# The batch loop of all five engine programs, changed from a runtime loop to Python unrolling

A Trainium2 kernel in raw Bass, reviewed for correctness before it was run.

## The reference

~~~python
import numpy as np
import jax
import jax.numpy as jnp
def _softmax(x, axis=-1):
    return jax.nn.softmax(x, axis=axis)
def _gelu(x):
    return jax.nn.gelu(x, approximate=True)
def _silu(x):
    return jax.nn.silu(x)
def _sigmoid(x):
    return jax.nn.sigmoid(x)
def _layernorm(x, axis=-1, eps=1e-05):
    m = jnp.mean(x, axis=axis, keepdims=True)
    v = jnp.var(x, axis=axis, keepdims=True)
    return (x - m) / jnp.sqrt(v + eps)
def _scatter_add(tgt, idx, src, axis=0):
    return tgt.at[idx].add(src)
def _segment_sum(src, seg, n):
    return jax.ops.segment_sum(src, seg, n)
kernel_name = 'mk_xattn_ffn_d2_seqx_r4_38396b'
def setup_inputs(seed: int=0):
    np.random.seed(seed)
    _w = jnp.asarray
    def _rec_inputs():
        import jax
        import jax.numpy as jnp
        _rk = jax.random.key(seed)
        x = -0.0002928 + 1 * jax.random.normal(jax.random.fold_in(_rk, 1), (64, 128, 256), jnp.float32)
        _lenS = 128 - jax.random.randint(jax.random.fold_in(_rk, 7), (64,), 0, max(1, 128 // 4) + 1, jnp.int32)
        _lenS2 = 128 - jax.random.randint(jax.random.fold_in(_rk, 8), (64,), 0, max(1, 128 // 4) + 1, jnp.int32)
        _ctx_1024P = jax.random.normal(jax.random.fold_in(_rk, 11), (64, 16, 256), jnp.float32)
        _ctx_1024c = jax.random.dirichlet(jax.random.fold_in(_rk, 511), 0.3 * jnp.ones((16,), jnp.float32), (64, 128))
        _ctx_1024t = jnp.einsum('bsk,bkd->bsd', _ctx_1024c, _ctx_1024P)
        _ctx_1024t = _ctx_1024t * jax.lax.rsqrt(jnp.mean(jnp.square(_ctx_1024t)) + 1e-12) * 0.953939
        ctx_1024 = -1.39393e-06 + 0.999914 * (_ctx_1024t + 0.3 * jax.random.normal(jax.random.fold_in(_rk, 611), (64, 128, 256), jnp.float32))
        _validS = jnp.arange(128)[None, :] < _lenS[:, None]
        _validS2 = jnp.arange(128)[None, :] < _lenS2[:, None]
        _causal = jnp.tril(jnp.ones((128, 128), dtype=bool))
        mask_Bx1xSxS2_if1 = jnp.where(jnp.ones((64, 1, 128, 128), dtype=bool), 1, 0).astype(jnp.int32)
        return (x, ctx_1024, _lenS2, mask_Bx1xSxS2_if1)
    x, ctx_1024, _lenS2, mask_Bx1xSxS2_if1 = _rec_inputs()
    def _L0_xattn_setup():
        import jax, jax.numpy as jnp
        import numpy as np
        D_MODEL = 256
        H = 16
        D_K = D_MODEL // H
        NEG_INF = -1000000000.0
        key = jax.random.key(seed)
        ks = jax.random.split(key, 12)
        B, S = (2, 512)
        scale = 1.0 / np.sqrt(D_MODEL)
        inp = {'q': jax.random.normal(ks[0], (B, S, D_MODEL), dtype=jnp.float32), 'k': jax.random.normal(ks[1], (B, S, D_MODEL), dtype=jnp.float32), 'v': jax.random.normal(ks[2], (B, S, D_MODEL), dtype=jnp.float32), 'mask': jnp.ones((B, 1, S, S), dtype=jnp.int32), 'w_q': jax.random.normal(ks[3], (D_MODEL, D_MODEL), dtype=jnp.float32) * scale, 'b_q': jnp.zeros((D_MODEL,), dtype=jnp.float32), 'w_k': jax.random.normal(ks[4], (D_MODEL, D_MODEL), dtype=jnp.float32) * scale, 'b_k': jnp.zeros((D_MODEL,), dtype=jnp.float32), 'w_v': jax.random.normal(ks[5], (D_MODEL, D_MODEL), dtype=jnp.float32) * scale, 'b_v': jnp.zeros((D_MODEL,), dtype=jnp.float32), 'w_o': jax.random.normal(ks[6], (D_MODEL, D_MODEL), dtype=jnp.float32) * scale, 'b_o': jnp.zeros((D_MODEL,), dtype=jnp.float32)}
        return inp
    _L0_xattn_all = _L0_xattn_setup()
    _L0_xattn_in = {k: v for k, v in _L0_xattn_all.items() if k in ('w_q', 'b_q', 'w_k', 'b_k', 'w_v', 'b_v', 'w_o', 'b_o')}
    del _L0_xattn_all
    def _L0_ffn_setup():
        import jax, jax.numpy as jnp
        import numpy as np
        EPS = 1e-05
        def _quantize(W):
            gamma = jnp.mean(jnp.abs(W))
            return jnp.clip(jnp.round(W / (gamma + EPS)), -1.0, 1.0)
        key = jax.random.key(seed)
        k_x, k_w1, k_b1, k_w2, k_b2 = jax.random.split(key, 5)
        n_embd = 256
        d_ff = 4 * n_embd
        B, S = (4, 1024)
        bound1 = 1.0 / np.sqrt(n_embd)
        bound2 = 1.0 / np.sqrt(d_ff)
        x = jax.random.normal(k_x, (B, S, n_embd), dtype=jnp.float32)
        W1 = jax.random.uniform(k_w1, (d_ff, n_embd), jnp.float32, -bound1, bound1)
        b1 = jax.random.uniform(k_b1, (d_ff,), jnp.float32, -bound1, bound1)
        W2 = jax.random.uniform(k_w2, (n_embd, d_ff), jnp.float32, -bound2, bound2)
        b2 = jax.random.uniform(k_b2, (n_embd,), jnp.float32, -bound2, bound2)
        return {'x': x, 'W1': W1, 'b1': b1, 'W2': W2, 'b2': b2}
    _L0_ffn_all = _L0_ffn_setup()
    _L0_ffn_in = {k: v for k, v in _L0_ffn_all.items() if k in ('W1', 'b1', 'W2', 'b2')}
    del _L0_ffn_all
    def _L1_xattn_setup():
        import jax, jax.numpy as jnp
        import numpy as np
        import math
        NEG = -1000000.0
        key = jax.random.key(seed)
        ks = jax.random.split(key, 8)
        B, S, D = (4, 512, 256)
        std = 1.0 / math.sqrt(D)
        return {'queries': jax.random.normal(ks[0], (B, S, D), jnp.float32), 'keys': jax.random.normal(ks[1], (B, S, D), jnp.float32), 'values': jax.random.normal(ks[2], (B, S, D), jnp.float32), 'valid_len': jax.random.randint(ks[3], (B,), 1, S, dtype=jnp.int64 if jax.config.jax_enable_x64 else jnp.int32), 'W_q': jax.random.normal(ks[4], (D, D), jnp.float32) * std, 'W_k': jax.random.normal(ks[5], (D, D), jnp.float32) * std, 'W_v': jax.random.normal(ks[6], (D, D), jnp.float32) * std, 'W_o': jax.random.normal(ks[7], (D, D), jnp.float32) * std}
    _L1_xattn_all = _L1_xattn_setup()
    _L1_xattn_in = {k: v for k, v in _L1_xattn_all.items() if k in ('W_q', 'W_k', 'W_v', 'W_o')}
    del _L1_xattn_all
    def _L1_ffn_setup():
        import jax, jax.numpy as jnp
        import numpy as np
        E = 8
        D = 256
        DO = 256
        R = 64
        H = 64
        B, T = (8, 512)
        key = jax.random.key(seed)
        ks = jax.random.split(key, 12)
        s = lambda k, shape, fan: jax.random.normal(k, shape, jnp.float32) / np.sqrt(fan)
        return {'x': jax.random.normal(ks[0], (B, T, D), jnp.float32), 'W_base': s(ks[1], (D, DO), D), 'b_base': jnp.zeros((DO,), jnp.float32), 'Wd1': s(ks[2], (E, D, H), D), 'bd1': jnp.zeros((E, H), jnp.float32), 'Wd2': s(ks[3], (E, H, D), H), 'bd2': jnp.zeros((E, D), jnp.float32), 'Wa_down': s(ks[4], (E, D, R), D), 'ba_down': jnp.zeros((E, R), jnp.float32), 'Wa_up': s(ks[5], (E, R, DO), R), 'ba_up': jnp.zeros((E, DO), jnp.float32)}
    _L1_ffn_all = _L1_ffn_setup()
    _L1_ffn_in = {k: v for k, v in _L1_ffn_all.items() if k in ('W_base', 'b_base', 'Wd1', 'bd1', 'Wd2', 'bd2', 'Wa_down', 'ba_down', 'Wa_up', 'ba_up')}
    del _L1_ffn_all
    return {'x': x, 'ctx_1024': ctx_1024, '_lenS2': _lenS2, 'mask_Bx1xSxS2_if1': mask_Bx1xSxS2_if1, 'L0_xattn_w_q': _L0_xattn_in['w_q'], 'L0_xattn_b_q': _L0_xattn_in['b_q'], 'L0_xattn_w_k': _L0_xattn_in['w_k'], 'L0_xattn_b_k': _L0_xattn_in['b_k'], 'L0_xattn_w_v': _L0_xattn_in['w_v'], 'L0_xattn_b_v': _L0_xattn_in['b_v'], 'L0_xattn_w_o': _L0_xattn_in['w_o'], 'L0_xattn_b_o': _L0_xattn_in['b_o'], 'L0_ffn_W1': _L0_ffn_in['W1'], 'L0_ffn_b1': _L0_ffn_in['b1'], 'L0_ffn_W2': _L0_ffn_in['W2'], 'L0_ffn_b2': _L0_ffn_in['b2'], 'L1_xattn_W_q': _L1_xattn_in['W_q'], 'L1_xattn_W_k': _L1_xattn_in['W_k'], 'L1_xattn_W_v': _L1_xattn_in['W_v'], 'L1_xattn_W_o': _L1_xattn_in['W_o'], 'L1_ffn_W_base': _L1_ffn_in['W_base'], 'L1_ffn_b_base': _L1_ffn_in['b_base'], 'L1_ffn_Wd1': _L1_ffn_in['Wd1'], 'L1_ffn_bd1': _L1_ffn_in['bd1'], 'L1_ffn_Wd2': _L1_ffn_in['Wd2'], 'L1_ffn_bd2': _L1_ffn_in['bd2'], 'L1_ffn_Wa_down': _L1_ffn_in['Wa_down'], 'L1_ffn_ba_down': _L1_ffn_in['ba_down'], 'L1_ffn_Wa_up': _L1_ffn_in['Wa_up'], 'L1_ffn_ba_up': _L1_ffn_in['ba_up']}
def reference(x, ctx_1024, _lenS2, mask_Bx1xSxS2_if1, L0_xattn_w_q, L0_xattn_b_q, L0_xattn_w_k, L0_xattn_b_k, L0_xattn_w_v, L0_xattn_b_v, L0_xattn_w_o, L0_xattn_b_o, L0_ffn_W1, L0_ffn_b1, L0_ffn_W2, L0_ffn_b2, L1_xattn_W_q, L1_xattn_W_k, L1_xattn_W_v, L1_xattn_W_o, L1_ffn_W_base, L1_ffn_b_base, L1_ffn_Wd1, L1_ffn_bd1, L1_ffn_Wd2, L1_ffn_bd2, L1_ffn_Wa_down, L1_ffn_ba_down, L1_ffn_Wa_up, L1_ffn_ba_up):
    import jax
    import jax.numpy as jnp
    def _L0_xattn_ref(q, k, v, mask, w_q, b_q, w_k, b_k, w_v, b_v, w_o, b_o):
        import jax, jax.numpy as jnp
        import numpy as np
        D_MODEL = 256
        H = 16
        D_K = D_MODEL // H
        NEG_INF = -1000000000.0
        B, S, _ = q.shape
        query = q @ w_q + b_q
        key_p = k @ w_k + b_k
        value = v @ w_v + b_v
        def split(x):
            return x.reshape(B, S, H, D_K).transpose(0, 2, 1, 3)
        query, key_p, value = (split(query), split(key_p), split(value))
        scores = jnp.einsum('bhqd,bhkd->bhqk', query, key_p) / jnp.sqrt(jnp.asarray(D_K, dtype=query.dtype))
        scores = jnp.where(mask == 0, NEG_INF, scores)
        attn = jax.nn.softmax(scores, axis=-1)
        out = jnp.einsum('bhqk,bhkd->bhqd', attn, value)
        out = out.transpose(0, 2, 1, 3).reshape(B, S, H * D_K)
        return out @ w_o + b_o
    def _L0_ffn_ref(x, W1, b1, W2, b2):
        import jax, jax.numpy as jnp
        import numpy as np
        EPS = 1e-05
        def _quantize(W):
            gamma = jnp.mean(jnp.abs(W))
            return jnp.clip(jnp.round(W / (gamma + EPS)), -1.0, 1.0)
        Wq1 = _quantize(W1)
        Wq2 = _quantize(W2)
        h = jax.nn.relu(jnp.einsum('bsd,fd->bsf', x, Wq1) + b1)
        out = jnp.einsum('bsf,df->bsd', h, Wq2) + b2
        return out
    def _L1_xattn_ref(queries, keys, values, valid_len, W_q, W_k, W_v, W_o):
        import jax, jax.numpy as jnp
        import numpy as np
        import math
        NEG = -1000000.0
        NUM_HEADS = 16
        B, S, D = queries.shape
        hd = D // NUM_HEADS
        def split_heads(x):
            return x.reshape(B, -1, NUM_HEADS, hd).transpose(0, 2, 1, 3)
        q = split_heads(queries @ W_q.T)
        k = split_heads(keys @ W_k.T)
        v = split_heads(values @ W_v.T)
        scale = 1.0 / math.sqrt(hd)
        scores = jnp.einsum('bhqd,bhkd->bhqk', q, k) * scale
        kpos = jnp.arange(scores.shape[-1])
        pad_mask = kpos[None, None, None, :] >= valid_len[:, None, None, None]
        scores = jnp.where(pad_mask, NEG, scores)
        attn = jax.nn.softmax(scores, axis=-1)
        out = jnp.einsum('bhqk,bhkd->bhqd', attn, v)
        out = out.transpose(0, 2, 1, 3).reshape(B, -1, D)
        return out @ W_o.T
    def _L1_ffn_ref(x, W_base, b_base, Wd1, bd1, Wd2, bd2, Wa_down, ba_down, Wa_up, ba_up):
        import jax, jax.numpy as jnp
        import numpy as np
        E = 8
        D = 256
        DO = 256
        R = 64
        H = 64
        B, T = (8, 512)
        base = jnp.einsum('btd,do->bto', x, W_base) + b_base
        h = jax.nn.relu(jnp.einsum('btd,edh->ebth', x, Wd1) + bd1[:, None, None, :])
        recon = jnp.einsum('ebth,ehd->ebtd', h, Wd2) + bd2[:, None, None, :]
        losses = jnp.mean((recon - x[None]) ** 2, axis=(2, 3))
        idx = jnp.argmin(losses, axis=0)
        a = jax.nn.relu(jnp.einsum('btd,bdr->btr', x, Wa_down[idx]) + ba_down[idx][:, None, :])
        adapter_out = jnp.einsum('btr,bro->bto', a, Wa_up[idx]) + ba_up[idx][:, None, :]
        return base + adapter_out
    x = x + _L0_xattn_ref(_layernorm(x, axis=-1), ctx_1024, ctx_1024, mask_Bx1xSxS2_if1, L0_xattn_w_q, L0_xattn_b_q, L0_xattn_w_k, L0_xattn_b_k, L0_xattn_w_v, L0_xattn_b_v, L0_xattn_w_o, L0_xattn_b_o)
    x = x + _L0_ffn_ref(_layernorm(x, axis=-1), L0_ffn_W1, L0_ffn_b1, L0_ffn_W2, L0_ffn_b2)
    x = x + _L1_xattn_ref(_layernorm(x, axis=-1), ctx_1024, ctx_1024, _lenS2, L1_xattn_W_q, L1_xattn_W_k, L1_xattn_W_v, L1_xattn_W_o)
    x = x + _L1_ffn_ref(_layernorm(x, axis=-1), L1_ffn_W_base, L1_ffn_b_base, L1_ffn_Wd1, L1_ffn_bd1, L1_ffn_Wd2, L1_ffn_bd2, L1_ffn_Wa_down, L1_ffn_ba_down, L1_ffn_Wa_up, L1_ffn_ba_up)
    return x
_drawn_inputs = setup_inputs
def setup_inputs(seed=0):
    import zlib
    import numpy as np
    out = dict(_drawn_inputs(seed))
    spreads = {'L0_xattn_b_q': (0.0, 0.423),
     'L0_xattn_b_k': (0.0, 2.0),
     'L0_xattn_b_v': (0.0, 0.1),
     'L0_xattn_b_o': (0.0, 0.1),
     'L1_ffn_b_base': (0.0, 2.0),
     'L1_ffn_bd1': (0.0, 0.8),
     'L1_ffn_bd2': (0.0, 0.8),
     'L1_ffn_ba_down': (0.0, 2.0),
     'L1_ffn_ba_up': (0.0, 2.0)}
    factors = {'L0_ffn_b1': 8.0,
     'L0_ffn_b2': 183.411,
     'L1_xattn_W_q': 8.0,
     'L1_xattn_W_k': 8.0,
     'L1_xattn_W_v': 8.0,
     'L1_xattn_W_o': 8.0,
     'L1_ffn_W_base': 8.0,
     'L1_ffn_Wd1': 8.0,
     'L1_ffn_Wd2': 8.0,
     'L1_ffn_Wa_down': 8.0,
     'L1_ffn_Wa_up': 8.0}
    for name, (base, spread) in spreads.items():
        noise = np.random.default_rng([zlib.crc32(name.encode()), seed]).standard_normal(out[name].shape)
        drawn = base * np.exp(spread * noise) if base else spread * noise
        out[name] = jnp.asarray(drawn.astype(out[name].dtype))
    for name, factor in factors.items():
        out[name] = (out[name] * factor).astype(out[name].dtype)
    return out
~~~

## The kernel before

This version passed the check below.

Parts that the change does not touch are left out, as marked.

~~~python
from contextlib import ExitStack
import numpy as np
import concourse.bass as bass
from concourse import mybir
F32 = mybir.dt.float32
F16 = mybir.dt.float16
BF16 = mybir.dt.bfloat16
I32 = mybir.dt.int32
U32 = mybir.dt.uint32
ALU = mybir.AluOpType
ACT = mybir.ActivationFunctionType
AX = mybir.AxisListType
RADD = bass.bass_isa.ReduceOp.add
P = 128
B = 64
D = 256
KD = D // P
H = 16
HD = D // H
F = 1024
KF = F // P
E = 8
R = 64
CB = 4
NC = 2
IB = CB * NC
ITERS = B // IB
CT = CB * P
AW = KD * R + D + 1
UNITS = 2 * IB
UH = H // 2
PAIRS = H // 2
EARLY_K = (10, 14)
LAG = 3
EPS = 1e-5
HUGE = 3e38
ROUND = 1.5 * 2.0 ** 23
SCALE = 0.25
FILL = (-4e9, -4e6)
# ... lines 40 to 59 left out
def build(nc, x, ctx_in, lens, mask, wq0, bq0, wk0, bk0, wv0, bv0, wo0, bo0, w1t, b1, w2t, b2,
          wq1, wk1, wv1, wo1, w_base, wd1, bd1, wd2, bd2, adapters, out):
    with ExitStack() as ctx:
        def sb(name, shape, dt):
            return ctx.enter_context(nc.sbuf_tensor(name, shape, dt))
        def pb(name, shape):
            return ctx.enter_context(nc.psum_tensor(name, shape, F32))
        def sem(name):
            return ctx.enter_context(nc.semaphore(name))
# ... lines 69 to 132 left out
        S = [pb(f"psS{k}", [P, 1024]) for k in range(2)]
        T = [pb(f"psT{k}", [P, 512]) for k in range(2)]
        V = pb("psV", [P, 512])
        O = pb("psO", [P, 512])
# ... lines 137 to 189 left out
        STACK_K = 16 * 2 * 4 * 4
        STACK = STACK_K + 16 * 4 * 4
        GATHER = 16 * CB
# ... lines 193 to 212 left out
        WEIGHTS = [(ctx_w[:], rows(src)) for ctx_w, src in (
# ... lines 214 to 218 left out
                    (bd1s[:], bd1.rearrange("(m e) r -> (e r) m", e=2)),
                    (lens_i[:], lens.rearrange("(a n) -> a n", a=1).to_broadcast([P, B]))]
        WEIGHTS += [(wd1s[:, k], wd1[:, P * k:P * k + P, :].rearrange("e p r -> p e r")) for k in range(KD)]
        WEIGHTS += [(bd2s[:, :, k], bd2[:, P * k:P * k + P].rearrange("e p -> p e")) for k in range(KD)]
        WEIGHTS += [(wd2s[R * s:R * s + R, s:E:2, :], wd2[s:E:2].rearrange("e r d -> r e d")) for s in range(2)]
        N_W = len(WEIGHTS)
        N_ZEROS = 3
        block = ctx.enter_context(nc.Block())
        @block.sync
        def _(sp):
            n_ffn = 0
            for dst, src in ((w1_ld.rearrange("p (k f) -> p k f", k=KD), w1t.rearrange("(k p) f -> p k f", p=P)),
                             (w2_ld.rearrange("p (k d) -> p k d", k=KF), w2t.rearrange("(k p) d -> p k d", p=P))):
                sp.dma_start(dst, src).then_inc(ffn_w_loaded, 16)
                n_ffn += 1
            sp.wait_ge(zeros_set, N_ZEROS)
            with nc.allow_non_contiguous_dma(reason="biases, one or a few for each partition, once"):
                for dst, src in WEIGHTS:
                    sp.dma_start(dst, src).then_inc(w_loaded, 16)
            def load(b0):
                sp.dma_start(ctx_ld, cv[:, bass.ds(b0, IB), :]).then_inc(ctx_loaded, 16)
                sp.dma_start(x_ld, xv[:, bass.ds(b0, IB), :]).then_inc(x_loaded, 16)
                sp.dma_start(mask_ld, mv_dram[:, bass.ds(b0, IB), :]).then_inc(mask_loaded, 16)
            def stack(it, l, c, j):
                scores_ready.done(sp, it, UNITS * (l - 1) + 8 * c + 7)
                if j == 0:
                    if l:
                        ffn_ready.done(sp, it, 0)
                    else:
                        recon_ready.past(sp, it, NC * E - 1)
                qk_high.done(sp, it, part_index(l, c, j, KD - 1))
                qk_low.done(sp, it, part_index(l, c, j, KD - 1))
                for quad in range(4):
                    part = quad // 2 if j == 0 else quad % 2
                    src = packed[:, c, j, part].rearrange("p k t -> p (k t)")
                    for r in range(4):
                        if j == 0:
                            sp.dma_start(qst[32 * quad:32 * quad + 32, c, r].rearrange("p k t -> p (k t)"),
                                         src[32 * r:32 * r + 32]).then_inc(stacked[c], 16)
                        else:
                            for s in range(2):
                                row = 32 * quad + HD * s
                                sp.dma_start(kst[row:row + HD, c, r, s].rearrange("p k t -> p (k t)"),
                                             src[32 * r + HD * s:32 * r + HD * s + HD])\
                                    .then_inc(stacked[c], 16)
            load(0)
            stack(-1, 2, 0, 1)
            with sp.Fori(0, ITERS) as it:
                stack(it, 0, 0, 0)
                stack(it, 0, 1, 1)
                stack(it, 0, 1, 0)
                for c in range(NC):
                    stack(it, 1, c, 1)
                for c in range(NC):
                    stack(it, 1, c, 0)
                mixed_ready.done(sp, it, 2 * IB - 1)
                load((it + 1) % ITERS * IB)
                oproj_ready.done(sp, it, 2 * IB - 1)
                up_ready.past(sp, it, NC - 1)
                for c in range(NC):
                    for b in range(CB):
                        expert_found.done(sp, it, c * CB + b)
                        carry(sp, sp_tally)
                        e = sp.value_load(lidx[0:1, c * CB + b, 0:1], min_val=0, max_val=E - 1)
                        sp.dma_start(adapter[c][b], adapters[bass.ds(e, 1)].rearrange("a p n -> p (a n)"))\
                            .then_inc(gathered[c], 16)
                stack(it, 2, 0, 1)
            sp.wait_ge(stacked[0], ITERS * 2 * STACK + (STACK_K + 16))
            for loaded in (ctx_loaded, x_loaded, mask_loaded):
                sp.wait_ge(loaded, 16 * (ITERS + 1))
            sp.wait_ge(stored[0], 16 * (ITERS + 1))
            sp.wait_ge(stored[1], 16 * (ITERS + 1))
        @block.gpsimd
        def _(pool):
            for s in (veps_ready, rstd_ready, bias_added, shifted):
                s.prime(pool)
            nc.gpsimd.memset(ident[:], 0.0).then_inc(consts_set, 1)
            nc.gpsimd.memset(sel[:], 0.0).then_inc(consts_set, 1)
            nc.gpsimd.memset(ones[:], 1.0).then_inc(consts_ready, 1)
            nc.gpsimd.memset(mhalf[:], -0.5).then_inc(consts_ready, 1)
            nc.gpsimd.iota(kpos[:], pattern=[[1, P]], base=0, channel_multiplier=0,
                           allow_small_or_imprecise_dtypes=True).then_inc(consts_ready, 1)
            pool.wait_ge(consts_set, 2)
            nc.gpsimd.affine_select(out=ident[:], in_=ident[:], compare_op=ALU.not_equal, fill=1.0,
                                    base=0, pattern=[[-1, P]], channel_multiplier=1).then_inc(consts_ready, 1)
            nc.gpsimd.memset(sel[:, 0, 0:HD], 1.0).then_inc(consts_ready, 1)
            nc.gpsimd.memset(sel[:, 1, HD:2 * HD], 1.0).then_inc(consts_ready, 1)
            for w in range(2):
                pool.wait_ge(gamma_part, w + 1)
                nc.gpsimd.partition_all_reduce(gam[:, 2 + w:3 + w], gam[:, w:w + 1], P, RADD).then_inc(gamma_sum, 1)
            pool.wait_ge(w_loaded, 16 * N_W)
            pool.wait_ge(consts_ready, 7)
            def rstd_of(it, s, c):
                moments.done(pool, it, (s * NC + c) * CB + CB - 1)
                if s:
                    normed.done(pool, it, ((s - 1) * NC + c) * CB + CB - 1)
                else:
                    normed.past(pool, it, (3 * NC + c) * CB + CB - 1)
                b0 = c * CB
                carry(pool, pool_tally)
                nc.gpsimd.tensor_scalar(veps[:, b0:b0 + CB], mv[:, b0:b0 + CB, 1], EPS, None, ALU.add)\
                    .then_inc(veps_ready.sem, 1)
                veps_ready.done(pool, it, s * NC + c)
                nc.gpsimd.tensor_tensor(rstd[:, b0:b0 + CB], veps[:, b0:b0 + CB], mhalf[:, 0:CB], ALU.pow)\
                    .then_inc(rstd_ready.sem, 1)
            for c in range(NC):
                rstd_of(-1, 4, c)
            with pool.Fori(0, ITERS) as it:
                pool.wait_ge(x_loaded, it * 16 + 16)
                for c in range(NC):
                    pool.wait_ge(stored[c], it * 16 + 16)
                    nc.gpsimd.tensor_tensor(xr[:, c * CB:c * CB + CB, :], x_ld[:, c * CB:c * CB + CB, :],
                                            bob[:].unsqueeze(1).to_broadcast([P, CB, D]), ALU.add)\
                        .then_inc(bias_added.sem, 1)
                for l in range(2):
                    for u in range(UNITS):
                        g = UNITS * l + u
                        max_done.done(pool, it, g)
                        nc.gpsimd.tensor_tensor(sm[:, g % 4], sm[:, g % 4],
                                                mx[:, g % 4].unsqueeze(2).to_broadcast([P, UH, P]),
                                                ALU.subtract).then_inc(shifted.sem, 1)
                    for c in range(NC):
                        rstd_of(it, 2 * l + 1, c)
                    if l == 0:
                        for c in range(NC):
                            normed.done(pool, it, (NC + c) * CB + CB - 1)
                            blk = xr[:, c * CB:c * CB + CB, :]
                            nc.gpsimd.tensor_tensor(blk, blk, b2b[:].unsqueeze(1).to_broadcast([P, CB, D]),
                                                    ALU.add).then_inc(bias_added.sem, 1)
                        for c in range(NC):
                            rstd_of(it, 2, c)
                for c in range(NC):
                    rstd_of(it, 4, c)
        @block.scalar
        def _(act):
            for s in (ctxT_copied, xT_copied, qk_high, exp_done, probsT_copied, mixed_copied, h_relu, hd_relu,
                      squared, a_relu):
                s.prime(act)
            for c in range(NC):
                act.sem_inc(stored[c], 16)
                act.sem_inc(stacked[c], 16)
            act.wait_ge(w_loaded, 16 * N_W)
            def store(it, c):
                y_ready.done(act, it, c)
                act.dma_start(outv[:, bass.ds(it * IB + c * CB, CB), :],
                              xr[:, c * CB:c * CB + CB, :]).then_inc(stored[c], 16)
            def copy_xT(it, s, c):
                xT_ready.done(act, it, s * NC + c)
                if s == 0:
                    up_ready.past(act, it, c)
                elif s == 1:
                    q_ready.done(act, it, c)
                elif s == 2:
                    h_ready.done(act, it, 4 * c + 3)
                else:
# ... lines 374 to 378 left out
                    nc.scalar.activation(xT[c][:].rearrange("p k t -> p (k t)"), S[0][:], ACT.Copy)\
                        .then_inc(xT_copied.sem, 1)
            def high_parts(it, l, c, j):
                (k_ready if j else q_ready).done(act, it, 2 * l + c)
                if j:
                    act.wait_ge(stacked[c], (it * 2 + l) * STACK + 16)
                elif l:
                    ffn_ready.done(act, it, 1)
                src = S[0] if j else S[1]
                for m in range(KD):
                    nc.scalar.activation(packed[:, c, j, 0, m], src[:, m * CT:m * CT + CT], ACT.Identity,
                                         bias=bqk[:, l % 2, j, m:m + 1]).then_inc(qk_high.sem, 1)
            def attention(it, l):
                for t in range(UNITS + 2 + LAG):
                    if l == 0 and t in EARLY_K:
                        high_parts(it, 1, EARLY_K.index(t), 1)
                    if t >= 6 and t % 2 == 0 and (t - 6) // 2 < IB:
                        g = l * IB + (t - 6) // 2
                        mixed_ready.done(act, it, g)
                        oproj_ready.slot(act, it, g, 2)
                        nc.scalar.activation(mixed[:, g % 2], V[:], ACT.Copy).then_inc(mixed_copied.sem, 1)
                    if 2 <= t < UNITS + 2:
                        g = UNITS * l + t - 2
                        shifted.done(act, it, g)
                        nc.scalar.activation(sm[:, g % 4], sm[:, g % 4], ACT.Exp, scale=SCALE)\
                            .then_inc(exp_done.sem, 1)
                    if LAG <= t < UNITS + LAG:
                        u = t - LAG
                        g = UNITS * l + u
                        if g >= 2:
                            mixed_ready.done(act, it, g // 2 - 1)
                        else:
                            mixed_ready.past(act, it, 2 * IB - 1)
                            bound_ready.done(act, it, 0)
                        for q in range(2):
                            probsT_ready.done(act, it, 2 * g + q)
                            nc.scalar.activation(pT[:, u % 2, 4 * q:4 * q + 4].rearrange("p h t -> p (h t)"),
                                                 T[q][:], ACT.Copy).then_inc(probsT_copied.sem, 1)
            def next_keys(it):
                for c in range(NC):
                    ctxT_ready.done(act, it, NC + c)
                    v_ready.done(act, it, 2 * NC - 1)
                    nc.scalar.activation(ctxT[:, c].rearrange("p k t -> p (k t)"), S[c][:], ACT.Copy)\
                        .then_inc(ctxT_copied.sem, 1)
                for c in range(NC):
                    high_parts(it, 2, c, 1)
            next_keys(-1)
            with act.Fori(0, ITERS) as it:
                for l in range(2):
                    for c in range(NC):
                        copy_xT(it, 2 * l, c)
                        high_parts(it, l, c, 0)
                    attention(it, l)
                    if l == 0:
                        for c in range(NC):
                            copy_xT(it, 1, c)
                            for m in range(KF):
                                if m % 2 == 0:
                                    h_ready.done(act, it, (KF * c + m) // 2)
                                    if KF * c + m >= 4:
                                        h_low.done(act, it, (KF * c + m) // 2 - 2)
                                    else:
                                        squared.past(act, it, squared.per - 1)
                                nc.scalar.activation(work[:, m // 2 % 2, m % 2],
                                                     S[(m // 2 + 1) % 2][:, (m % 2) * CT:(m % 2) * CT + CT],
                                                     ACT.Relu, bias=b1s[:, m:m + 1]).then_inc(h_relu.sem, 1)
                for c in range(NC):
                    copy_xT(it, 3, c)
                    scores_ready.done(act, it, 2 * UNITS - 1)
                    for m in range(E // 2):
                        if m % 2 == 0:
                            hd_ready.done(act, it, 2 * c + m // 2)
                        nc.scalar.activation(hd[c][:, m], S[(m // 2 + 1) % 2][:, (m % 2) * CT:(m % 2) * CT + CT],
                                             ACT.Relu, bias=bd1s[:, m:m + 1]).then_inc(hd_relu.sem, 1)
                    if c == 0:
                        loss_ready.past(act, it, NC - 1)
                    for e in range(E):
                        diffed.done(act, it, (E * c + e) * KD + 1)
                        for b in range(CB):
                            blk = work[:, e % 2, :, P * b:P * b + P]
                            k = (c * CB + b) * E + e
                            nc.scalar.activation(blk, blk, ACT.Square, accum_out=acc[:, k:k + 1])\
                                .then_inc(squared.sem, 1)
                next_keys(it)
                for c in range(NC):
                    down_ready.done(act, it, c)
                    if c:
                        up_ready.done(act, it, c - 1)
                    else:
                        up_ready.past(act, it, NC - 1)
                    for b in range(CB):
                        nc.scalar.activation(aT[0:R, P * b:P * b + P], T[c][0:R, P * b:P * b + P], ACT.Relu,
                                             bias=adapter[c][b][0:R, AW - 1:AW]).then_inc(a_relu.sem, 1)
                for c in range(NC):
                    store(it, c)
        @block.vector
        def _(dve):
# ... lines 476 to 580 left out
                        mixed_copied.done(dve, it, g)
                        den = mixed[:, g % 2, 2 * P:4 * P]
                        nc.vector.reciprocal(den, den).then_inc(recip_done.sem, 1)
                        recip_done.done(dve, it, g)
                        nc.vector.tensor_tensor(attT[:, g % 2], attT[:, g % 2], den, ALU.mult)\
                            .then_inc(attT_ready.sem, 1)
                    if b2_ >= 0 and b2_ % 2 == 0 and b2_ // 2 < IB:
                        b = b2_ // 2
                        g = l * IB + b
                        oproj_ready.done(dve, it, g)
                        if l == 0:
                            bias_added.done(dve, it, b // CB)
                        nc.vector.tensor_tensor(xr[:, b], O[:, 0:D], xr[:, b], ALU.add).then_inc(att_added.sem, 1)
                    if b3_ >= 0 and b3_ % 2 == 0 and b3_ // 2 < IB:
                        statistics(it, 2 * l + 1, b3_ // 2)
                    if t - 11 >= 0 and t % 2 == 1 and (t - 11) // 2 < IB:
                        aggregate(it, 2 * l + 1, (t - 11) // 2)
                    if t == 19:
                        normalise(it, 2 * l + 1, 0)
                normalise(it, 2 * l + 1, 1)
            def bounds(it):
                scores_ready.past(dve, it, 2 * UNITS - 1)
                masked.past(dve, it, 2 * UNITS - 1)
                dve.wait_ge(mask_loaded, it * 16 + 16)
                nc.vector.tensor_scalar(bound[:, 0], mask_ld, 0.0, HUGE, ALU.not_equal, ALU.mult)\
                    .then_inc(bound_part.sem, 1)
                for b in range(IB):
                    ins = nc.vector.tensor_scalar(bound[:, 1, b], kpos[:], lens_f[:, bass.ds(it * IB + b, 1)], HUGE, ALU.is_lt,
                                                  ALU.mult)
                ins.then_inc(bound_part.sem, 1)
                bound_part.done(dve, it, 0)
                nc.vector.tensor_scalar(bound[:, 0], bound[:, 0], FILL[0], None, ALU.add)\
                    .then_inc(bound_ready.sem, 1)
                bound_part.done(dve, it, 1)
                nc.vector.tensor_scalar(bound[:, 1], bound[:, 1], FILL[1], None, ALU.add)\
                    .then_inc(bound_ready.sem, 1)
            def next_moments(it):
                for c in range(NC):
                    for b in range(CB):
                        statistics(it, 4, c * CB + b)
                    for b in range(CB):
                        aggregate(it, 4, c * CB + b)
            next_moments(-1)
            for c in range(NC):
                normalise(-1, 4, c)
            for c in range(NC):
                low_parts(-1, 2, c, 1)
            with dve.Fori(0, ITERS) as it:
                for l in range(2):
                    if l:
                        for c in range(NC):
                            normalise(it, 2, c)
                    for c in range(NC):
                        low_parts(it, l, c, 0)
                        values(it, l, c)
                    if l == 0:
                        bounds(it)
                    attention(it, l)
                    if l == 0:
                        for c in range(NC):
                            xT_copied.done(dve, it, NC + c)
                            nc.vector.tensor_tensor(xs16[c][:, 1].rearrange("p k t -> p (k t)"), S[0][:],
                                                    xs16[c][:, 0].rearrange("p k t -> p (k t)"),
                                                    ALU.subtract).then_inc(x_low.sem, 1)
                            if c == 0:
                                scores_ready.done(dve, it, UNITS - 1)
                            else:
                                for k in range(NC):
                                    dve.wait_ge(stacked[k], (it * 2 + 1) * STACK + (STACK_K + 16))
                            for j in range(KF // 2):
                                h_relu.done(dve, it, KF * c + 2 * j + 1)
                                nc.vector.tensor_copy(hh[c][:, 2 * j:2 * j + 2], work[:, j % 2])\
                                    .then_inc(h_high.sem, 1)
                                h_high.done(dve, it, 4 * c + j)
                                nc.vector.tensor_tensor(hl[c][:, 2 * j:2 * j + 2], work[:, j % 2],
                                                        hh[c][:, 2 * j:2 * j + 2], ALU.subtract)\
                                    .then_inc(h_low.sem, 1)
                        for c in range(NC):
                            ffn_ready.done(dve, it, c)
                            bias_added.done(dve, it, NC + c)
                            blk = xr[:, c * CB:c * CB + CB].rearrange("p b d -> p (b d)")
                            nc.vector.tensor_tensor(blk, S[1][:], blk, ALU.add).then_inc(ffn_added.sem, 1)
                            for b in range(CB):
                                statistics(it, 2, c * CB + b)
                            for b in range(CB):
                                aggregate(it, 2, c * CB + b)
                def choose(c):
                    loss_ready.done(dve, it, c)
                    k = c * CB * E
                    best_loss.past(dve, it, NC * CB - 1)
                    nc.vector.tensor_scalar(lneg[:, k:k + CB * E], V[0:1, 0:CB * E], -1.0, None, ALU.mult)\
                        .then_inc(loss_out.sem, 1)
                    loss_out.done(dve, it, c)
                    carry(dve, dve_tally)
                    for b in range(CB):
# ... lines 676 to 711 left out
        def _(pe):
            for s in (ctxT_ready, xT_ready, q_ready, k_ready, v_ready, scores_ready, probsT_ready,
                      mixed_ready, oproj_ready, h_ready, ffn_ready, hd_ready, recon_ready, loss_ready,
                      down_ready, up_ready):
                s.prime(pe)
            pe.wait_ge(w_loaded, 16 * N_W)
            pe.wait_ge(consts_ready, 7)
            pe.wait_ge(quant, 13)
            reader = {"S0": (y_ready, 0), "S1": (y_ready, 1), "T0": (a_relu, CB - 1), "T1": (a_relu, 2 * CB - 1),
                      "V": (loss_out, 1), "O": (att_added, 2 * IB - 1)}
            first = dict(reader)
            seen = set()
            def claim(it, tile, signal_, n):
                sig, m = reader[tile]
                if tile in seen:
                    sig.done(pe, it, m)
                else:
                    sig.past(pe, it, m)
                seen.add(tile)
                reader[tile] = (signal_, n)
# ... lines 732 to 737 left out
            def transpose_x(it, s, c):
                claim(it, "S0", *((x_low, c) if s == 1 else (xT_copied, s * NC + c)))
                normed.done(pe, it, s * IB + c * CB + CB - 1)
                flip(it, S[0], xn[c], xT_ready)
            def project(dst, w, src, last):
# ... lines 743 to 750 left out
            def next_keys(it):
                pe.wait_ge(ctx_loaded, it * 16 + 32)
                for c in range(NC):
                    claim(it, f"S{c}", ctxT_copied, NC + c)
                    flip(it, S[c], ctx_ld[:, c * CB:c * CB + CB], ctxT_ready)
                for c in range(NC):
                    ctxT_copied.done(pe, it, NC + c)
                    project_k(it, 2, c)
            def attention(it, l):
                def scores(u):
# ... lines 761 to 763 left out
                    if u % 8 == 0:
                        pe.wait_ge(stacked[c], (it * 2 + l + 1) * STACK + 16)
                    t0 = (b % CB) * P
                    for a in range(4):
# ... lines 768 to 771 left out
                def transposes(u):
                    g = UNITS * l + u
                    exp_done.done(pe, it, g)
                    for q in range(2):
                        claim(it, f"T{q}", probsT_copied, 2 * g + q)
                        for h in range(4):
                            ins = nc.tensor.transpose(T[q][:, h * P:h * P + P], sm[:, g % 4, 4 * q + h], ident[:])
                        ins.then_inc(probsT_ready.sem, 1)
                def mix(u):
                    g = UNITS * l + u
                    b, half = u // 2, u % 2
                    c = b // CB
                    if half == 0:
                        claim(it, "V", mixed_copied, l * IB + b)
                        v_copied.done(pe, it, l * IB + b)
                    probsT_copied.done(pe, it, 2 * g + 1)
                    for part in range(2):
                        for s in range(2):
                            for a in range(4):
                                pair = 4 * half + a
                                w = v2[:, c, b % CB, pair, 2 * s:2 * s + 2] if part == 0 else sel[:, s]
                                if part == 0:
                                    w = w.rearrange("p s d -> p (s d)")
                                ins = nc.tensor.matmul(
                                    V[32 * a:32 * a + 32, (2 * part + half) * P:(2 * part + half) * P + P], w,
                                    pT[:, half, 2 * a + s], start=(s == 0), stop=(s == 1))
                    if half:
                        ins.then_inc(mixed_ready.sem, 1)
                def output(b):
                    g = l * IB + b
                    claim(it, "O", att_added, g)
                    attT_ready.done(pe, it, g)
                    for k in range(KD):
                        ins = nc.tensor.matmul(O[:, 0:D], attT[:, g % 2, k * P:k * P + P], wo[l][:, k],
                                               start=(k == 0), stop=(k == KD - 1))
                    ins.then_inc(oproj_ready.sem, 1)
                for t in range(UNITS + LAG + 5):
                    if l == 0 and t in EARLY_K:
                        project_k(it, 1, EARLY_K.index(t))
                    if t < UNITS:
                        scores(t)
                    if LAG <= t < UNITS + LAG:
                        transposes(t - LAG)
                    if LAG + 1 <= t < UNITS + LAG + 1:
                        mix(t - LAG - 1)
                    if t >= 8 and t % 2 == 0 and (t - 8) // 2 < IB:
                        output((t - 8) // 2)
            next_keys(-1)
            qk_low.done(pe, -1, part_index(2, NC - 1, 1, KD - 1))
            ctxT_copied.done(pe, -1, 2 * NC - 1)
            reader.update(first)
            seen.clear()
            with pe.Fori(0, ITERS) as it:
                for l in range(2):
                    for c in range(NC):
                        transpose_x(it, 2 * l, c)
                        claim(it, "S1", qk_low, part_index(l, c, 0, KD - 1))
                        xT_copied.done(pe, it, 2 * l * NC + c)
                        project(S[1], wq[l], xT[c], q_ready)
                        if l == 0:
                            ctxT_copied.done(pe, it, c)
                        claim(it, "S1", v_copied, l * IB + c * CB + CB - 1)
                        for b in range(CB):
                            for k in range(KD):
                                ins = nc.tensor.matmul(S[1][:, b * D:b * D + D], ctxT[:, c, k, b * P:b * P + P],
                                                       wv[l][:, k], start=(k == 0), stop=(k == KD - 1))
                        ins.then_inc(v_ready.sem, 1)
                    attention(it, l)
                    if l == 0:
                        for c in range(NC):
                            transpose_x(it, 1, c)
                            x_low.done(pe, it, c)
                            for j in range(KF // 2):
                                claim(it, f"S{(j + 1) % 2}", h_relu, KF * c + 2 * j + 1)
                                for m in range(2):
                                    f0 = (2 * j + m) * P
                                    for n in range(2 * KD):
                                        k, part = n // 2, n % 2
                                        ins = nc.tensor.matmul(S[(j + 1) % 2][:, m * CT:m * CT + CT],
                                                               w1q[:, k, f0:f0 + P], xs16[c][:, part, k],
                                                               start=(n == 0), stop=(n == 2 * KD - 1))
                                ins.then_inc(h_ready.sem, 1)
                        for c in range(NC):
                            claim(it, "S1", ffn_added, c)
                            h_low.done(pe, it, 4 * c + 3)
                            for b in range(CB):
                                for n in range(2 * KF):
                                    k, part = n // 2, (hh, hl)[n % 2][c]
                                    ins = nc.tensor.matmul(S[1][:, b * D:b * D + D], part[:, k, b * P:b * P + P],
                                                           w2q[:, k], start=(n == 0), stop=(n == 2 * KF - 1))
                            ins.then_inc(ffn_ready.sem, 1)
                for c in range(NC):
                    transpose_x(it, 3, c)
                    xT_copied.done(pe, it, 3 * NC + c)
                    for j in range(2):
                        claim(it, f"S{(j + 1) % 2}", hd_relu, 4 * c + 2 * j + 1)
                        for m in range(2):
                            e0 = 2 * (2 * j + m)
                            for k in range(KD):
                                ins = nc.tensor.matmul(S[(j + 1) % 2][:, m * CT:m * CT + CT],
# ... lines 872 to 874 left out
                    for e in range(E):
                        claim(it, f"S{(e + 1) % 2}", diffed, (E * c + e) * KD + 1)
                        hd_relu.done(pe, it, 4 * c + e // 2)
                        for m in range(KD):
                            ins = nc.tensor.matmul(S[(e + 1) % 2][:, m * CT:m * CT + CT],
# ... lines 880 to 882 left out
                    claim(it, "V", loss_out, c)
                    squared.done(pe, it, CB * E * (c + 1) - 1)
                    nc.tensor.matmul(V[0:1, 0:CB * E], ones[:], acc[:, CB * E * c:CB * E * c + CB * E],
                                     start=True, stop=True).then_inc(loss_ready.sem, 1)
                next_keys(it)
                for c in range(NC):
                    pe.wait_ge(gathered[c], it * GATHER + GATHER)
                    claim(it, f"T{c}", a_relu, c * CB + CB - 1)
                    for b in range(CB):
# ... lines 892 to 896 left out
                    for b in range(CB):
                        for k in range(KD):
                            nc.tensor.matmul(S[c][:, b * D:b * D + D], xT[c][:, k, b * P:b * P + P], wb[:, k],
                                             start=(k == 0), stop=False)
                        a_relu.done(pe, it, c * CB + b)
                        ins = nc.tensor.matmul(S[c][:, b * D:b * D + D], aT[:, b * P:b * P + P], adapter[c][b][0:R + 2, KD * R:KD * R + D],
                                               start=False, stop=True)
                    ins.then_inc(up_ready.sem, 1)
            assert reader == first, reader
_ARGS = [
# ... lines 907 to 914 left out
_TRANSPOSED = {"w1t", "w2t", "wq1", "wk1", "wv1", "wo1"}
# ... lines 916 to 924 left out
def kernel(**inputs):
    import concourse.bacc as bacc
    from concourse.bass_utils import run_bass_kernel_spmd
    nc = bacc.Bacc("TRN2", target_bir_lowering=False, num_devices=1)
    arrays, args = {}, []
    for name, key in _ARGS:
# ... lines 931 to 933 left out
        args.append(nc.dram_tensor(f"in_{name}", a.shape, mybir.dt.from_np(a.dtype), kind="ExternalInput").ap())
# ... lines 935 to 937 left out
    args.append(nc.dram_tensor("in_adapters", a.shape, F32, kind="ExternalInput").ap())
    y = nc.dram_tensor("out_y", (B, P, D), F32, kind="ExternalOutput").ap()
# ... lines 940 to 944 left out
~~~

## The change

The kernel walks 64 batch items in `ITERS` = 8 trips of `IB` = 8, and each engine had its own runtime `Fori` over the trips. The change replaces all five with `for it in range(ITERS)`, so every trip is emitted as straight-line code. Trip numbers become Python integers, which makes semaphore thresholds, DRAM slices and the `lens_f` column constants and removes loop branches and register arithmetic. The work within a trip and the signals between engines are meant to stay the same.

~~~diff
--- before.py
+++ after.py
@@ -262,9 +262,9 @@
                                              src[32 * r + HD * s:32 * r + HD * s + HD])\
                                     .then_inc(stacked[c], 16)
             load(0)
             stack(-1, 2, 0, 1)
-            with sp.Fori(0, ITERS) as it:
+            for it in range(ITERS):
                 stack(it, 0, 0, 0)
                 stack(it, 0, 1, 1)
                 stack(it, 0, 1, 0)
                 for c in range(NC):
@@ -322,9 +322,9 @@
                 nc.gpsimd.tensor_tensor(rstd[:, b0:b0 + CB], veps[:, b0:b0 + CB], mhalf[:, 0:CB], ALU.pow)\
                     .then_inc(rstd_ready.sem, 1)
             for c in range(NC):
                 rstd_of(-1, 4, c)
-            with pool.Fori(0, ITERS) as it:
+            for it in range(ITERS):
                 pool.wait_ge(x_loaded, it * 16 + 16)
                 for c in range(NC):
                     pool.wait_ge(stored[c], it * 16 + 16)
                     nc.gpsimd.tensor_tensor(xr[:, c * CB:c * CB + CB, :], x_ld[:, c * CB:c * CB + CB, :],
@@ -422,9 +422,9 @@
                         .then_inc(ctxT_copied.sem, 1)
                 for c in range(NC):
                     high_parts(it, 2, c, 1)
             next_keys(-1)
-            with act.Fori(0, ITERS) as it:
+            for it in range(ITERS):
                 for l in range(2):
                     for c in range(NC):
                         copy_xT(it, 2 * l, c)
                         high_parts(it, l, c, 0)
@@ -624,9 +624,9 @@
             for c in range(NC):
                 normalise(-1, 4, c)
             for c in range(NC):
                 low_parts(-1, 2, c, 1)
-            with dve.Fori(0, ITERS) as it:
+            for it in range(ITERS):
                 for l in range(2):
                     if l:
                         for c in range(NC):
                             normalise(it, 2, c)
@@ -820,9 +820,9 @@
             qk_low.done(pe, -1, part_index(2, NC - 1, 1, KD - 1))
             ctxT_copied.done(pe, -1, 2 * NC - 1)
             reader.update(first)
             seen.clear()
-            with pe.Fori(0, ITERS) as it:
+            for it in range(ITERS):
                 for l in range(2):
                     for c in range(NC):
                         transpose_x(it, 2 * l, c)
                         claim(it, "S1", qk_low, part_index(l, c, 0, KD - 1))
~~~

## The check

The check is the build for the chip, then a run in the instruction-level simulator with its race detector on. The run must end, and the outputs must be finite and agree with the reference within bounds. The ways it can end:

A. it passes
B. a data race: two accesses to the same memory (SBUF, PSUM or DRAM) that nothing orders, a PSUM bank conflict among them
C. a semaphore race: a wait that different increments can meet, or an increment or clear that is not ordered with a wait and can change what the wait sees
D. deadlock or hang: instructions wait on each other for ever, whether the build finds the cycle, the simulator stops, or the run times out
E. NaN or inf turns up in an output or on the way
F. wrong values: finite, but they differ from the reference by more than the check allows
G. a read of memory that was never written or still holds another tile's data, or an access out of bounds
H. the build refuses the kernel: no space, an operand or instruction that the hardware rules do not allow, or a check of the builder such as low-precision accumulation
I. the chip stops the program with an error

## The review, before the run

The main risk is Python state that the builder changes while it traces a loop body. Under `Fori` the body is traced once. Now it is traced eight times, and anything the first trace leaves behind is seen by the second.

**PE: `reader` and `seen` (least trusted place).** `claim` picks its wait from trace-time state:
- `if tile in seen: sig.done(pe, it, m)`, otherwise `sig.past(pe, it, m)`.
- Other uses show the meaning. `done(it, n)` waits for event n of trip `it`; `past(it, n)` waits for event n of the trip before.
- `seen.clear()` stands once, before the loop. With one trace, the first claim of each tile was therefore always `past`, which was right for every trip.

Unrolled, trip by trip:
- Trip 0: `seen` is empty. `transpose_x(0, 0, 0)` claims "S0" with reader `(y_ready, 0)` and calls `y_ready.past(pe, 0, 0)`, which does not block. By the end of the trip all six tiles S0, S1, T0, T1, V and O are in `seen`. `reader` is back at `first`, as the final `assert reader == first` demands, so "S0" holds `(y_ready, 0)` again.
- Trip 1: `seen` is not cleared. The first claim of "S0" finds the tile in `seen` and emits `y_ready.done(pe, 1, 0)`. This asks for the first output of trip 1, while the wait that is needed is for trip 0.

Nothing can meet that wait:
- `y_ready` has `NC` = 2 events per trip. Counted without priming, 2 exist after trip 0 and the wait wants 3.
- The third comes from the final DVE add of trip 1, which consumes S[0] after `up_ready` of trip 1.
- PE issues `up_ready` at the end of trip 1, behind the blocked wait in its own in-order stream.

The other engines then stall behind PE:
- ACT stops in `copy_xT(1, 0, 0)` at `xT_ready.done`.
- DVE stops for trip-1 projections that depend on that copy.
- SP stops in `stack(1, 0, 0, 0)` at `qk_high.done`.
- Pool stops at `max_done.done(pool, 1, 0)`.

No other engine increments `y_ready`. The same defect waits behind it for "S1" `(y_ready, 1)`, "T0"/"T1" `(a_relu, ...)`, "V" `(loss_out, 1)` and "O" `(att_added, 2 * IB - 1)`.

The final assert does not catch this. It compares `reader` with `first`, and these agree after every trip; it does not look at `seen`.

**Other engines' loops.** The visible ACT, Pool and SP code chooses `past` or `done` from `g`, `s`, `c`, `l`, `j` and `m`, never from a trace-time set. These choices remain right for each integer `it`. Parts of the DVE program and the `carry` helper are not shown.

**DMA counts.** `STACK_K` = 512 and `STACK` = 768, so two stacks per trip give 1536. The waits `(it * 2 + l) * STACK + 16` and `gathered` at `it * GATHER + GATHER` take the same values with integers. `stored[c]` is pre-incremented by 16 and gains 16 per trip, matching `it * 16 + 16`. Safe.

**Slices.** `load((it + 1) % ITERS * IB)` wraps to 0 on the last trip as before. `bass.ds(it * IB + b, 1)` peaks at column 63 of 64. In bounds.

**Build.** The prologue already calls several of the same helpers with the integer -1, so integer arithmetic in those is exercised. Code size grows eightfold, which costs build time. The value-loaded expert index remains a register.

**Races, PSUM and numerics.** Trip 0 emits the same compute and DMA operations. In trip 1 the changed PE wait is stricter than the old one and stops PE before it writes S[0], so it opens no PSUM overlap. Shapes, start and stop flags and dtypes are untouched.

Chances: A 3%, B 2%, C 1%, D 91%, E 0.5%, F 1%, G 0.5%, H 1%, I 0%.

Forecast: D.

## The result

The version deadlocked.

~~~text
DeadlockException: Deadlock detected!
simulate(): machine quiescent with 19 timeline(s) still parked — deadlock:
  core 0 I-16034: parked on SemWait { wait: SyncWait { sync_type: semaphore, id: 146, ant_name: Some("y_ready"), wait_mode: sem_ge_imm, wait_value: Some(5), wait_reg: None }, receive_overhead_ns: 12 }
  core 0 I-3107: parked on SemWait { wait: SyncWait { sync_type: semaphore, id: 134, ant_name: Some("max_done"), wait_mode: sem_ge_imm, wait_value: Some(65), wait_reg: None }, receive_overhead_ns: 35 }
  core 0 I-3109: parked on DeviceAcquire { device: Engine { engine: Pool, component: WAIT_STAGE }, role: OTHER, parts: DeviceParts { mask: 65535, mode: 0 } }
  core 0 I-3111: parked on DeviceAcquire { device: Engine { engine: Pool, component: WAIT_STAGE }, role: OTHER, parts: DeviceParts { mask: 65535, mode: 0 } }
  core 0 I-3113: parked on DeviceAcquire { device: Engine { engine: Pool, component: WAIT_STAGE }, role: OTHER, parts: DeviceParts { mask: 65535, mode: 0 } }
  core 0 I-3115: parked on DeviceAcquire { device: Engine { engine: Pool, component: WAIT_STAGE }, role: OTHER, parts: DeviceParts { mask: 65535, mode: 0 } }
  core 0 I-3117: parked on DeviceAcquire { device: Engine { engine: Pool, component: WAIT_STAGE }, role: OTHER, parts: DeviceParts { mask: 65535, mode: 0 } }
  core 0 I-3119: parked on DeviceAcquire { device: Engine { engine: Pool, component: WAIT_STAGE }, role: OTHER, parts: DeviceParts { mask: 65535, mode: 0 } }
  core 0 I-3121: parked on DeviceAcquire { device: Engine { engine: Pool, component: WAIT_STAGE }, role: OTHER, parts: DeviceParts { mask: 65535, mode: 0 } }
  core 0 I-3123: parked on DeviceAcquire { device: Engine { engine: Pool, component: WAIT_STAGE }, role: OTHER, parts: DeviceParts { mask: 65535, mode: 0 } }
  core 0 I-3131: parked on DeviceAcquire { device: Engine { engine: Pool, component: ISSUE_QUEUE }, role: OTHER, parts: DeviceParts { mask: 65535, mode: 0 } }
  core 0 I-4445: parked on SemWait { wait: SyncWait { sync_type: semaphore, id: 101, ant_name: Some("xT_ready"), wait_mode: sem_ge_imm, wait_value: Some(17), wait_reg: None }, receive_overhead_ns: 4 }
  core 0 I-466: parked on SemWait { wait: SyncWait { sync_type: semaphore, id: 118, ant_name: Some("qk_high"), wait_mode: sem_ge_imm, wait_value: Some(38), wait_reg: None }, receive_overhead_ns: 0 }
  core 0 I-8690: parked on SemWait { wait: SyncWait { sync_type: semaphore, id: 118, ant_name: Some("qk_high"), wait_mode: sem_ge_imm, wait_value: Some(37), wait_reg: None }, receive_over
~~~

## The repair

A later version passed the same check. Against the failing version:

~~~diff
--- before.py
+++ after.py
@@ -814,20 +814,20 @@
                         transposes(t - LAG)
                     if LAG + 1 <= t < UNITS + LAG + 1:
                         mix(t - LAG - 1)
                     if t >= 8 and t % 2 == 0 and (t - 8) // 2 < IB:
                         output((t - 8) // 2)
             next_keys(-1)
             qk_low.done(pe, -1, part_index(2, NC - 1, 1, KD - 1))
             ctxT_copied.done(pe, -1, 2 * NC - 1)
             reader.update(first)
-            seen.clear()
             for it in range(ITERS):
+                seen.clear()
                 for l in range(2):
                     for c in range(NC):
                         transpose_x(it, 2 * l, c)
                         claim(it, "S1", qk_low, part_index(l, c, 0, KD - 1))
                         xT_copied.done(pe, it, 2 * l * NC + c)
                         project(S[1], wq[l], xT[c], q_ready)
                         if l == 0:
                             ctxT_copied.done(pe, it, c)
                         claim(it, "S1", v_copied, l * IB + c * CB + CB - 1)
~~~

## Why

**The fault.** It lies in the PE program. `claim` chooses its wait from a Python set filled while the code is traced: `if tile in seen: sig.done(pe, it, m)`, otherwise `sig.past(pe, it, m)`. The set was emptied once, by the `seen.clear()` before the loop.

Under `pe.Fori` the body was traced once. The first claim of each PSUM tile was therefore always a `past`: wait for the reader of the trip before. Under `for it in range(ITERS)` the body is traced eight times. After the first tracing S0, S1, T0, T1, V and O are all in `seen`, while `reader` is back at `first`.

In trip 1, `transpose_x(1, 0, 0)` claims "S0". It finds the tile in `seen` and emits `y_ready.done(pe, 1, 0)`, the first output event of trip 1 itself.

**The cycle in code order.** The waiter is the S0 claim at the start of PE's trip-1 body. The holder is the up projection at the end of the same body, which raises `up_ready`. The DVE add that raises `y_ready` needs S[0] after that projection; its lines are left out, but `"S0": (y_ready, 0)` and `y_ready.done(act, it, c)` in `store` show its role. PE thus waits for an event that only its own later instructions make possible.

**The numbers.** `y_ready` has `NC` = 2 events per trip. With one trip's worth of priming, the count after trip 0 is 2 + 2 = 4. Event 0 of trip 1 is number 5, the `wait_value: Some(5)` of I-16034. The intended `past` would ask for 3.

The other parked waits fit the same rule:
- `xT_ready` has 8 events per trip. 8 primed plus 8 from trip 0 make 16, and ACT in `copy_xT(1, 0, 0)` wants 17.
- `max_done` is waited on 32 times per trip. 32 + 32 = 64, and Pool wants 65. The Pool entries parked on `WAIT_STAGE` and `ISSUE_QUEUE` are held up in the same engine.
- `qk_high` gets 4 increments in the prologue and 16 per trip. With 16 primed, 36 exist after trip 0. SP's first stack of trip 1 needs the second of the next two, 38. The wait for 37 fits DVE's low parts, whose lines are left out.

These four are consequences. Each needs PE to write S0 in trip 1, directly or down the chain.

**The repair.** The added `seen.clear()` inside the loop removes the fault. The first claim of every tile in every trip is a `past` again, the wait that the single `Fori` trace produced. This is a cure: `y_ready.past(pe, it, 0)` is the wait that keeps PE from overwriting S[0] before the previous trip's read.

Dropping the `seen.clear()` before the loop changes nothing, since the clear in trip 0 also removes what `next_keys(-1)` added. `reader.update(first)` needs no repeat, because `reader` returns to `first` in each trip. The repair leaves all five loops unrolled and passes, so unrolling SP, Pool, ACT and DVE was not at fault.

**Not settled.** `prime`, `done`, `past` and `part_index` are left out, so the priming amounts are inferred from the values. The message is cut off, with 14 of 19 parked timelines visible. Whether the stale claims of S1, T0, T1, V and O would each hang alone was not run; by the code they have the same form.

## On a chip

It would hang on a chip too: the semaphore wait is part of the emitted PE program, and only work behind it in the same stream can lead to its being met. This rests on the code and on the Trainium skill's page "Debugging Trainium Hangs", which names unsatisfiable semaphore waits as a cause of kernel hangs and describes the timeout that follows; no chip run is shown.

## The review in hindsight

The review was right in cause and letter. The deciding step was to treat `seen` as state that survives from one tracing of the body to the next: "Trip 1: `seen` is not cleared. The first claim of "S0" finds the tile in `seen` and emits `y_ready.done(pe, 1, 0)`". It then counted the events and found the third to depend on a PE instruction behind the blocked wait in PE's own stream.

Its "2 exist after trip 0 and the wait wants 3", counted without priming, is the message's 5 once two primed events are added. Its places for ACT (`xT_ready`), SP (`qk_high`) and Pool (`max_done`) all appear among the parked waits.

It also saw why `assert reader == first, reader` stays silent: the assert looks at `reader`, which is correct after each trip, and never at `seen`.

One statement went beyond the visible code: that the third event "comes from the final DVE add of trip 1" depends on DVE lines that are left out. The run bears out the conclusion.

## What to carry to other kernels

When a runtime loop becomes Python unrolling, list every Python object that the body reads and changes while it is traced, and ask what it holds when the second trip is traced. State reset once before the loop was reset for every trip only because the body was traced once. Where a helper chooses between a wait on this trip and a wait on the trip before, write out the threshold for trip 1 and find the instruction that supplies the last increment; if it stands later in the waiter's own stream, or, as here, on another engine behind something that does, the program hangs. An assert over one piece of such state says nothing about the others.
